# A change to a kernel

A Trainium2 kernel in raw Bass. Each change is traced through the code before it is run; then its result is given, and at the end why.

## The inputs

From the reference program:

~~~python
kernel_name = 'mk_xattn_seq_d1_seqx_r8_1af5b7'
_drawn_inputs = setup_inputs
def setup_inputs(seed: int=0):
    np.random.seed(seed)
    _w = jnp.asarray
    def _rec_inputs():
        import jax
        import jax.numpy as jnp
        _rk = jax.random.key(seed)
        x = -0.0002928 + 1 * jax.random.normal(jax.random.fold_in(_rk, 1), (16, 100, 128), jnp.float32)
        _lenS = 100 - jax.random.randint(jax.random.fold_in(_rk, 7), (16,), 0, max(1, 100 // 4) + 1, jnp.int32)
        _lenS2 = 1444 - jax.random.randint(jax.random.fold_in(_rk, 8), (16,), 0, max(1, 1444 // 4) + 1, jnp.int32)
        _ctx_1024P = jax.random.normal(jax.random.fold_in(_rk, 11), (16, 16, 128), jnp.float32)
        _ctx_1024c = jax.random.dirichlet(jax.random.fold_in(_rk, 511), 0.3 * jnp.ones((16,), jnp.float32), (16, 1444))
        _ctx_1024t = jnp.einsum('bsk,bkd->bsd', _ctx_1024c, _ctx_1024P)
        _ctx_1024t = _ctx_1024t * jax.lax.rsqrt(jnp.mean(jnp.square(_ctx_1024t)) + 1e-12) * 0.953939
        ctx_1024 = -1.39393e-06 + 0.999914 * (_ctx_1024t + 0.3 * jax.random.normal(jax.random.fold_in(_rk, 611), (16, 1444, 128), jnp.float32))
        return (x, ctx_1024)
    x, ctx_1024 = _rec_inputs()
    def _L0_xattn_setup():
        import jax, jax.numpy as jnp
        import numpy as np
        NUM_HEADS = 16
        NEG = jnp.float32(-2 ** 32 + 1)
        key = jax.random.key(seed)
        ks = jax.random.split(key, 6)
        B, S, D = (2, 256, 128)
        init = (2.0 / (D + D)) ** 0.5
        return {'queries': jax.random.normal(ks[0], (B, S, D), jnp.float32), 'keys': jax.random.normal(ks[1], (B, S, D), jnp.float32), 'values': jax.random.normal(ks[2], (B, S, D), jnp.float32), 'Wq': jax.random.normal(ks[3], (D, D), jnp.float32) * init, 'bq': jnp.zeros((D,), jnp.float32), 'Wk': jax.random.normal(ks[4], (D, D), jnp.float32) * init, 'bk': jnp.zeros((D,), jnp.float32), 'Wv': jax.random.normal(ks[5], (D, D), jnp.float32) * init, 'bv': jnp.zeros((D,), jnp.float32)}
    _L0_xattn_all = _L0_xattn_setup()
    _L0_xattn_in = {k: v for k, v in _L0_xattn_all.items() if k in ('Wq', 'bq', 'Wk', 'bk', 'Wv', 'bv')}
    del _L0_xattn_all
    return {'x': x, 'ctx_1024': ctx_1024, 'L0_xattn_Wq': _L0_xattn_in['Wq'], 'L0_xattn_bq': _L0_xattn_in['bq'], 'L0_xattn_Wk': _L0_xattn_in['Wk'], 'L0_xattn_bk': _L0_xattn_in['bk'], 'L0_xattn_Wv': _L0_xattn_in['Wv'], 'L0_xattn_bv': _L0_xattn_in['bv']}
def setup_inputs(seed=0):
    import zlib
    import numpy as np
    out = dict(_drawn_inputs(seed))
    spreads = {'L0_xattn_bq': (0.0, 0.8), 'L0_xattn_bk': (0.0, 2.0), 'L0_xattn_bv': (0.0, 0.1)}
    factors = {}
    for name, (base, spread) in spreads.items():
        noise = np.random.default_rng([zlib.crc32(name.encode()), seed]).standard_normal(out[name].shape)
        drawn = base * np.exp(spread * noise) if base else spread * noise
        out[name] = jnp.asarray(drawn.astype(out[name].dtype))
    for name, factor in factors.items():
        out[name] = (out[name] * factor).astype(out[name].dtype)
    return out
~~~

## The kernel

This version passes the check below. Parts that the changes do not touch are left out, as marked.

~~~python
from contextlib import ExitStack
import concourse.bass as bass
from concourse import mybir
F32 = mybir.dt.float32
F32R = mybir.dt.float32r
I32 = mybir.dt.int32
ALU = mybir.AluOpType
ACT = mybir.ActivationFunctionType
AX = mybir.AxisListType
P = 128
BANK = 512
SLOTS = 4
HEADS = 16
QUAD = 4
PAIR = 2
VCOLS = 32
TILE = 64
SCORE_SLOTS = 3
PROB_SLOTS = 6
LEAD = 3
BOUND_LIMIT = 60.0
DEN_FLOOR = 1e-30
WARM_UPS = 9
NEG = float(2 ** 32)
# ... lines 25 to 36 left out
):
    B, SQ, D = x.shape
    SK = ctxT.shape[2]
    DH = D // HEADS
    SCALE = 1.0 / DH ** 0.5
    KT = -(-SK // P)
    SKP = KT * P
    KTILE = -(-SK // KT)
    SKT = KT * KTILE
    QUADS = HEADS // QUAD
    PAIRS = HEADS // PAIR
    HALVES = 2
    HALF_PAIRS = PAIRS // HALVES
    HALF_QUADS = QUADS // HALVES
    UNITS = KT * HALVES
    TILES = P // TILE
    TILE_HEADS = QUAD // TILES
    TCOLS = TILE_HEADS * SQ
    QCOLS = QUAD * SQ
    PCOLS = PAIR * SQ
    VW = D + 1
    VGROUP = 3
    VGROUPS = KT // VGROUP
    KCHUNKS = SKP // BANK
    KPARTS = 4
    KCOLS = SK // KPARTS
    assert KPARTS * KCOLS == SK and KCHUNKS <= KPARTS
    QB = 4
    QGROUPS = B // QB
    assert D == P and DH * QUAD == 32 and VGROUP * VW <= BANK and HALF_PAIRS * VCOLS == P
    assert UNITS % SCORE_SLOTS == 0 and UNITS % PROB_SLOTS == 0 and B % 2 == 0 and B % QB == 0
    assert LEAD == SCORE_SLOTS and UNITS % LEAD == 0
    assert QB * SQ <= BANK and 2 * QB * SQ <= SK and QGROUPS <= QUADS and QCOLS <= BANK and HALVES * PCOLS <= BANK
    SPANS = 4
    SPAN = SQ // SPANS
    assert SPANS * SPAN == SQ and SPAN <= 32 and HALVES * PAIR * SPANS * 32 == BANK and VCOLS == 32
    EARLY_UNITS = VGROUPS // HALF_QUADS
    CYCLE = LEAD
    CYCLES = UNITS // CYCLE
    Q_BANKS = (3, 6, 7, 6)
    K_BANKS = (0, 1, 2)
    V_BANKS = (0, 1, 2, 3)
    Q_SPREAD_BANK = 4
    K_SPREAD_BANKS = (4, 5, 6, 7)
    assert SLOTS * DH == 32 and TILES in (1, HALF_QUADS) and HALF_QUADS * QCOLS == HALF_PAIRS * PCOLS
    BY_COPY = BANK // KTILE * KTILE
    COPY_UNITS = BANK // KTILE * HALVES
    Q_HIGH, Q_LOW, K_HIGH, K_LOW = range(4)
    ctx = ExitStack()
    with ctx:
        def sb(name, shape, dt=F32):
            return ctx.enter_context(nc.sbuf_tensor(name, shape, dt))
        def sem(name):
            return ctx.enter_context(nc.semaphore(name))
        wq_sb = sb("wq_sb", [P, D])
        wk_sb = sb("wk_sb", [P, D])
        wq_mixed = sb("wq_mixed", [P, D])
        wk_mixed = sb("wk_mixed", [P, D])
        wv_sb = sb("wv_sb", [P, VW])
# ... lines 96 to 108 left out
        k_cent = sb("k_cent", [P, SKP])
        k_high = sb("k_high", [P, SK], F32R)
        k_low = sb("k_low", [P, SK], F32R)
        k_parts = sb("k_parts", [P, 2, QUADS, SKT], F32R)
        k_chunk_max = sb("k_chunk_max", [P, KPARTS])
        k_max = sb("k_max", [P, B])
        late_high = sb("late_high", [P, QGROUPS - 1, QB * SQ], F32R)
        late_low = sb("late_low", [P, QGROUPS - 1, QB * SQ], F32R)
        v_biased = sb("v_biased", [P, VGROUPS, VGROUP, D])
        keep = sb("keep", [P, KT])
        values = sb("values", [P, 2, KT, PAIRS, VCOLS])
# ... lines 120 to 126 left out
        flat_mask = sb("flat_mask", [P, QB, SPANS, VCOLS])
# ... lines 128 to 147 left out
        g_x = v_biased[0:SQ, 0, 0, :]
        xT_sb = values[:, 1].rearrange("p a b c -> p (a b c)")[:, 0:B * SQ]
        q_high = k_parts[:, 1, 0, 0:QB * SQ]
        q_low = k_parts[:, 1, 1, 0:QB * SQ]
        psum = ctx.enter_context(nc.psum_tensor("psum", [P, SCORE_SLOTS * HALF_QUADS + 2, BANK], F32))
        scores_ps = psum[:, 0:SCORE_SLOTS * HALF_QUADS, :].rearrange("p (a b) c -> p a b c", b=HALF_QUADS)
# ... lines 154 to 156 left out
        o_last = work_ps.rearrange("p (h j g r) -> p h j g r", h=HALVES, j=PAIR, g=SPANS)
        first_xT_loaded = sem("first_xT_loaded")
        xT_loaded = sem("xT_loaded")
        wq_loaded = sem("wq_loaded")
        bq_loaded = sem("bq_loaded")
        bk_loaded = sem("bk_loaded")
        wk_loaded = sem("wk_loaded")
        wv_loaded = sem("wv_loaded")
        first_keys_loaded = [sem(f"first_keys_loaded{c}") for c in range(KCHUNKS)]
        key_loaded = [sem("even_keys_loaded"), sem("odd_keys_loaded")]
        pads_zeroed = sem("pads_zeroed")
        ones_ready = sem("ones_ready")
        table_loaded = sem("table_loaded")
        wq_permuted = sem("wq_permuted")
        wk_permuted = sem("wk_permuted")
        values_zeroed = sem("values_zeroed")
        ident_ready = sem("ident_ready")
        mask_step = sem("mask_step")
        q_projected = sem("q_projected")
        q_relued = sem("q_relued")
        q_split = sem("q_split")
        base_step = sem("base_step")
        selectors_made = sem("selectors_made")
        first_q_selected = sem("first_q_selected")
        first_q_spread = sem("first_q_spread")
        first_k_selected = sem("first_k_selected")
        first_k_spread = sem("first_k_spread")
        q_replicated = sem("q_replicated")
        rows_picked = sem("rows_picked")
        mask_turned = sem("mask_turned")
        groups_made = sem("groups_made")
        rows_grouped = sem("rows_grouped")
        late_high_ready = sem("late_high_ready")
        late_split = sem("late_split")
        late_replicated = sem("late_replicated")
        q_maxed = sem("q_maxed")
        residual_loaded = [sem("even_residual_loaded"), sem("odd_residual_loaded")]
        first_projected = sem("first_projected")
        first_evacuated = sem("first_evacuated")
        work_filled = sem("work_filled")
        work_free = sem("work_free")
        k_max_ready = sem("k_max_ready")
        first_k_low = sem("first_k_low")
        k_high_ready = sem("k_high_ready")
        k_cent_ready = sem("k_cent_ready")
        k_low_ready = sem("k_low_ready")
# ... lines 203 to 241 left out
        SUMS = 1
        FIRST_WORKS = SUMS + KPARTS + VGROUPS + KPARTS + 1
        WORKS = VGROUPS + KPARTS
        def works_before(b):
            if isinstance(b, int) and b == 0:
                return 0
            skipped = KPARTS if isinstance(b, int) and b == B - 1 else 0
            return FIRST_WORKS + WORKS * (b - 1) - skipped
        def unit_of(b, u):
            if isinstance(b, int) and b == B - 1:
                half, kt = divmod(u, KT)
                return kt, half
            return divmod(u, HALVES)
        def by_spans(ap, b, c):
            return row(ap, b).rearrange("(g r) (h c e) -> c r h g e", r=SPAN, h=HALVES, e=PAIR * DH)[c]
        def store_last(eng, half, pieces):
            eng.wait_ge(out_ready, B + half)
            for c in pieces:
                at = c * VCOLS
                eng.dma_start(by_spans(out, B - 1, c)[:, half], residual[at:at + SPAN, (B - 1) % 2, half]
                              ).then_inc(out_stored, 16)
        def pairs_loop(eng, first, last, body):
            with nc.Fori(0, (last - first) // 2, engines=[eng.engine], hint_back_edge=True) as i:
                for k in range(2):
                    body(first + k + 2 * i, (first + k) % 2)
        def general_path(eng, body, after=lambda: None):
            eng.wait_ge(path_chosen, 1)
            passed = eng.value_load(bounded[0:1, 0:1], min_val=0, max_val=B)
            with eng.If(passed < B):
                with nc.Fori(0, B, engines=[eng.engine]) as b:
                    body(b)
                after()
        def row(ap, b):
            return ap[b] if isinstance(b, int) else ap[bass.ds(b, 1)].rearrange("a p n -> (a p) n")
        block = ctx.enter_context(nc.Block())
        @block.sync
        def _(sp):
            def load_keys(b, parity):
                sp.dma_start(keyT[:, parity, 0:SK], row(ctxT, b)).then_inc(key_loaded[parity], 16)
            def replicate(parity, source, slots, at=0):
                for s in slots:
                    sp.dma_start(k_parts[s:P:SLOTS, parity, :, at:SK].bitcast(F32),
                                 source[:, at:SK].bitcast(F32)).then_inc(k_replicated, 16)
            def spread_keys(b, parity):
                sp.wait_ge(k_high_ready, b + 1)
                replicate(parity, k_high, (0, 2))
                sp.wait_ge(k_low_ready, 2 * b + 1)
                replicate(parity, k_low, (1, 3))
            def load_residual(b, parity):
                for c in range(HALF_PAIRS):
                    at = c * VCOLS
                    sp.dma_start(residual[at:at + SPAN, parity], by_spans(x, b, c)
                                 ).then_inc(residual_loaded[parity], 16)
            def store(b, parity):
                sp.wait_ge(out_ready, b + 1)
                for c in range(HALF_PAIRS):
                    at = c * VCOLS
                    sp.dma_start(by_spans(out, b, c), residual[at:at + SPAN, parity]).then_inc(out_stored, 16)
            sp.dma_start(wk_sb[:], Wk).then_inc(wk_loaded, 16)
            for c in range(KCHUNKS):
                end = min((c + 1) * BANK, SK)
                sp.dma_start(keyT[:, 0, c * BANK:end], ctxT[0][:, c * BANK:end]
                             ).then_inc(first_keys_loaded[c], 16)
            sp.dma_start(wv_sb[:, 0:D], Wv).then_inc(wv_loaded, 16)
            sp.dma_start(bv_sb[:], bv.to_broadcast([P, D])).then_inc(wv_loaded, 16)
            sp.wait_ge(first_keys_loaded[KCHUNKS - 1], 16)
            load_keys(1, 1)
            sp.wait_ge(k_high_ready, 1)
            replicate(0, k_high, (0, 2), BY_COPY)
            sp.wait_ge(k_low_ready, 1)
            replicate(0, k_low, (1, 3), BY_COPY)
            sp.wait_ge(pads_zeroed, 4)
            load_residual(0, 0)
            load_residual(1, 1)
            for ready, count, source, slots in ((q_relued, 2, q_high, (0, 1)), (q_split, 2, q_low, (2, 3))):
                sp.wait_ge(ready, count)
                for n in slots:
                    sp.dma_start(query_rep[n:P:SLOTS, :, 0:QB * SQ].bitcast(F32),
                                 source.bitcast(F32)).then_inc(q_replicated, 16)
            sp.wait_ge(first_evacuated, KCHUNKS + VGROUPS)
            load_keys(2, 0)
            sp.wait_ge(first_q_selected, 1)
            sp.wait_ge(q_replicated, 16 * SLOTS)
            spread_keys(1, 1)
            sp.wait_ge(work_filled, SUMS + KPARTS + VGROUPS)
            load_keys(3, 1)
            sp.wait_ge(scores_ready, UNITS)
# ... lines 329 to 334 left out
            def batch(b, parity, load=True, spread=True):
                store(b - 1, 1 - parity)
                if load:
                    sp.wait_ge(work_filled, works_before(b) + VGROUPS)
                    load_keys(b + 3, 1 - parity)
                sp.wait_ge(out_stored, 16 * HALF_PAIRS * b)
                load_residual(b + 1, 1 - parity)
                if spread:
                    sp.wait_ge(scores_ready, UNITS * (b + 1))
                    spread_keys(b + 2, parity)
            pairs_loop(sp, 1, B - 3, batch)
            batch(B - 3, (B - 3) % 2, load=False)
            batch(B - 2, (B - 2) % 2, load=False, spread=False)
            store(B - 2, B % 2)
            store_last(sp, 0, range(HALF_PAIRS))
            store_last(sp, 1, range(0, HALF_PAIRS, 2))
            sp.wait_ge(out_stored, 16 * HALF_PAIRS * (B + 1))
            def general(b):
                sp.dma_start(g_x, row(x, b)).then_inc(g_x_loaded, 16)
                sp.dma_start(keyT[:, 0, 0:SK], row(ctxT, b)).then_inc(g_loaded, 16)
                sp.wait_ge(g_out_made, b + 1)
                sp.dma_start(row(out, b), g_out).then_inc(g_stored, 16)
            general_path(sp, general, lambda: sp.wait_ge(g_stored, 16 * B))
        @block.gpsimd
        def _(pool):
            nc.gpsimd.memset(quad_base[:], 1.0).then_inc(base_step, 1)
            pool.wait_ge(base_step, 1)
            nc.gpsimd.affine_select(out=quad_base[:], in_=quad_base[:], compare_op=ALU.is_equal, fill=0.0, base=0,
                                    pattern=[[-1, QUADS], [-QUADS, 32]], channel_multiplier=1).then_inc(base_step, 1)
            nc.gpsimd.memset(blockmask[:], 0.0).then_inc(mask_step, 1)
            pool.wait_ge(mask_step, 1)
            for h in range(QUAD):
                nc.gpsimd.memset(blockmask[32 * h:32 * h + 32, h % TILE_HEADS:h % TILE_HEADS + 1], 1.0
                                 ).then_inc(mask_step, 1)
            pool.wait_ge(mask_step, 1 + QUAD)
            nc.gpsimd.memset(keyT[:, :, SK:SKP], 0.0).then_inc(pads_zeroed, 1)
            nc.gpsimd.memset(wv_sb[:, D:VW], 1.0).then_inc(pads_zeroed, 1)
            nc.gpsimd.memset(ident[:], 0.0).then_inc(ident_ready, 1)
            pool.wait_ge(ident_ready, 1)
            nc.gpsimd.affine_select(out=ident[:], in_=ident[:], compare_op=ALU.not_equal, fill=1.0, base=0,
                                    pattern=[[-1, P]], channel_multiplier=1).then_inc(ident_ready, 1)
            pool.wait_ge(ident_ready, 2)
            nc.gpsimd.memset(values[:, 0, :, :, PAIR * DH + 1:], 0.0).then_inc(values_zeroed, 1)
            nc.gpsimd.memset(k_parts[:, :, :, SK:SKT].bitcast(F32), 0.0).then_inc(pads_zeroed, 1)
            nc.gpsimd.memset(residual[:], 0.0).then_inc(pads_zeroed, 1)
            nc.gpsimd.memset(flat_mask[:, :, :, SPAN:], 0.0)
            nc.gpsimd.memset(group_mask[:], 0.0).then_inc(groups_made, 1)
            pool.wait_ge(groups_made, 1)
            for g in range(QGROUPS):
                nc.gpsimd.memset(group_mask[g * VCOLS:(g + 1) * VCOLS, g:g + 1], 1.0).then_inc(groups_made, 1)
            pool.wait_ge(groups_made, 1 + QGROUPS)
            nc.gpsimd.memset(row_pick[:], 1.0).then_inc(rows_picked, 1)
            pool.wait_ge(rows_picked, 1)
            for c in range(HALF_PAIRS):
                rows = slice(c * VCOLS, (c + 1) * VCOLS)
                nc.gpsimd.affine_select(out=row_pick[rows], in_=row_pick[rows], compare_op=ALU.is_equal, fill=0.0,
                                        base=0, pattern=[[0, HALF_PAIRS], [-1, VCOLS]], channel_multiplier=1
                                        ).then_inc(rows_picked, 1)
            pool.wait_ge(rows_picked, 1 + HALF_PAIRS)
            pool.wait_ge(first_evacuated, KCHUNKS + VGROUPS)
            pool.wait_ge(work_filled, SUMS)
            nc.gpsimd.memset(values[:, 1, :, :, PAIR * DH + 1:], 0.0).then_inc(values_zeroed, 1)
        @block.scalar
        def _(act):
            act.dma_start(bk_sb[:], bk.rearrange("(t i) o -> i t o", t=QUADS), allow_slow_non_contiguous=True
                          ).then_inc(bk_loaded, 16)
            act.dma_start(bq_sb[:], bq.rearrange("(t i) o -> i t o", t=QUADS), allow_slow_non_contiguous=True
                          ).then_inc(bq_loaded, 16)
            act.dma_start(xT_sb[:, 0:QB * SQ].rearrange("p (b q) -> p b q", b=QB), xT[:, 0:QB, :]
                          ).then_inc(first_xT_loaded, 16)
            act.dma_start(wq_sb[:], Wq).then_inc(wq_loaded, 16)
            act.dma_start(xT_sb[:, QB * SQ:].rearrange("p (b q) -> p b q", q=SQ), xT[:, QB:, :]
                          ).then_inc(xT_loaded, 16)
            def relu_queries(g):
                act.wait_ge(q_projected, g + 1)
                for target in (queryT[:, g * QB * SQ:(g + 1) * QB * SQ], q_high)[0:2 if g == 0 else 1]:
                    nc.scalar.activation(target, psum[:, Q_BANKS[g], 0:QB * SQ], ACT.Relu, bias=bq_sb[:]
                                         ).then_inc(q_relued, 1)
            act.wait_ge(ones_ready, 1)
            nc.scalar.activation(unused[:], ones[:, 0:1], ACT.Exp).then_inc(table_loaded, 1)
            act.wait_ge(bq_loaded, 16)
            relu_queries(0)
            act.wait_ge(first_q_selected, 1)
            act.wait_ge(mask_step, 1 + QUAD)
            for h in range(TILE_HEADS):
                nc.scalar.activation(query_bd[:, 0, :, h * SQ:(h + 1) * SQ],
                                     psum[:, Q_SPREAD_BANK, 0:QUADS * SQ].rearrange("p (t q) -> p t q", q=SQ),
                                     ACT.Copy, scale=blockmask[:, h:h + 1]).then_inc(first_q_spread, 1)
            for t in range(QUADS):
                act.wait_ge(first_k_selected, t + 1)
                nc.scalar.activation(k_parts[:, 0, t, 0:BY_COPY], psum[:, K_SPREAD_BANKS[t], 0:BY_COPY],
                                     ACT.Copy).then_inc(first_k_spread, 1)
            def batch(b, parity):
                for u in range(UNITS):
                    act.wait_ge(scores_ready, UNITS * b + u + 1)
                    if not isinstance(b, int) or b > 0 or u >= PROB_SLOTS:
                        act.wait_ge(pv_done, UNITS * b + u + 1 - PROB_SLOTS)
                    nc.scalar.activation(probs[0:KTILE, u % PROB_SLOTS],
                                         scores_ps[0:KTILE, u % SCORE_SLOTS, :, 0:QCOLS],
                                         ACT.Exp, scale=SCALE).then_inc(probs_ready, 1)
                    if isinstance(b, int) and b == 0 and u + 1 < QGROUPS:
                        relu_queries(u + 1)
            batch(0, 0)
            pairs_loop(act, 1, B - 1, batch)
            batch(B - 1, 1)
            store_last(act, 1, range(1, HALF_PAIRS, 2))
            def general(b):
                with nc.Fori(0, HEADS, engines=[act.engine]) as h:
                    n = b * HEADS + h
                    act.wait_ge(g_masked, 4 * n + 4)
                    nc.scalar.activation(g_scores[:, 0:SK], g_scores[:, 0:SK], ACT.Exp, bias=g_stat[:, 1:2],
                                         accum_out=g_stat[:, 2:3]).then_inc(g_exped, 1)
            general_path(act, general)
        @block.tensor
        def _(pe):
            def work(index):
                if not isinstance(index, int) or index > 0:
                    pe.wait_ge(work_free, index)
            def project_keys(bank, parity, at, to):
                for m in range(0, P, VCOLS):
                    mm = nc.tensor.matmul(bank[m:m + VCOLS, 0:to - at], wk_mixed[:, m:m + VCOLS],
                                          keyT[:, parity, at:to], start=True, stop=True)
                return mm
            def project_values(bank, parity, g, n):
                at = (g * VGROUP + n) * KTILE
                for m in range(0, KTILE, VCOLS):
                    end = min(m + VCOLS, KTILE)
                    mm = nc.tensor.matmul(bank[m:end, n * VW:(n + 1) * VW],
                                          keyT[:, parity, at + m:at + end], wv_sb[:], start=True, stop=True)
                return mm
            def prepare(b, parity, k, index):
                if k == 0:
                    pe.wait_ge(key_loaded[parity], 8 * (b - parity) + 16 * parity)
                work(index)
                if k < KPARTS:
                    mm = project_keys(work_ps, parity, k * KCOLS, (k + 1) * KCOLS)
                else:
                    for n in range(VGROUP):
                        mm = project_values(work_ps, parity, k - KPARTS, n)
                mm.then_inc(work_filled, 1)
            def sum_queries(index):
                work(index)
                pe.wait_ge(q_relued, QGROUPS)
                for g in range(QGROUPS):
                    mm = nc.tensor.matmul(work_ps[g * VCOLS:(g + 1) * VCOLS, 0:QB * SQ], ones[:, 0:VCOLS],
                                          xT_sb[:, g * QB * SQ:(g + 1) * QB * SQ], start=True, stop=True)
                mm.then_inc(work_filled, 1)
            def pick_rows(index):
                work(index)
                pe.wait_ge(rows_picked, 1 + HALF_PAIRS)
                pe.wait_ge(rows_grouped, 1)
                nc.tensor.matmul(work_ps[:, 0:SPANS * B], row_pick[:].rearrange("p c r -> p (c r)"),
                                 group_rows[:].rearrange("p g n -> p (g n)"), start=True, stop=True
                                 ).then_inc(work_filled, 1)
# ... lines 489 to 509 left out
            def value_products(b, parity, u):
                kt, half = unit_of(b, u)
                last = isinstance(b, int) and b == B - 1
                if isinstance(b, int) and b == 0:
                    if u == 0:
                        pe.wait_ge(q_relued, 1 + QGROUPS)
                    if half == 0:
                        pe.wait_ge(v_ready, 1 + kt + 1)
# ... lines 518 to 533 left out
            NEXT, AFTER = 1, 2
            ROWS = -1
            KEYS = tuple((c, AFTER) for c in range(KPARTS))
            VALUES = tuple((KPARTS + g, NEXT) for g in range(VGROUPS))
            SIDE_WORK = tuple((step,) for step in VALUES + KEYS)
            FIRST_SIDE_WORK = (((0, NEXT),), ((1, NEXT), (2, NEXT)), ((3, NEXT), VALUES[0]), VALUES[1:2],
                               VALUES[2:3], (VALUES[3], KEYS[0]), KEYS[1:3], (KEYS[3], (ROWS, NEXT)))
            LAST_SIDE_WORK = ((),) * CYCLES
            assert CYCLES == len(SIDE_WORK) == len(FIRST_SIDE_WORK) == len(LAST_SIDE_WORK)
            def batch(b, parity, first=False, last=False, keys=True):
                used = SUMS if first else works_before(b)
                side = FIRST_SIDE_WORK if first else LAST_SIDE_WORK if last else SIDE_WORK
                def next_scores(u):
                    if u < UNITS:
                        scores(b, parity, u)
                    elif not last:
                        scores(b + 1, 1 - parity, u - UNITS)
                def side_work(step):
                    nonlocal used
                    k, ahead = step
                    if k == ROWS:
                        pick_rows(used)
                        used = used + 1
                    elif keys or ahead == NEXT:
                        prepare(b + ahead, (parity + ahead) % 2, k, used)
                        used = used + 1
                for cycle in range(CYCLES):
                    units = range(cycle * CYCLE, (cycle + 1) * CYCLE)
                    early = 0 if first and cycle == 0 else max(len(side[cycle]) - 1, 0)
                    for step in side[cycle][:early]:
                        side_work(step)
                    for u in units:
                        next_scores(u + LEAD)
                    for step in side[cycle][early:]:
                        side_work(step)
                    if last and cycle == 1:
                        check_batches(used)
                    if last and cycle == 2:
                        count_batches()
                    for u in units:
                        value_products(b, parity, u)
                return used
            def check_batches(used):
                pe.wait_ge(selectors_ready, 1)
                work(used)
                pe.wait_ge(bound_made, 1)
                nc.tensor.matmul(work_ps[0:B, 0:HEADS], bound_terms[:], head_sum[:], start=True, stop=True)
                pe.wait_ge(kept_counted, B)
                nc.tensor.matmul(work_ps[0:B, HEADS:HEADS + 1], kept_keys[0:KTILE], ones[0:KTILE, 0:1],
                                 start=True, stop=True).then_inc(checks_summed, 1)
            def count_batches():
                pe.wait_ge(check_step, 4)
                nc.tensor.matmul(work_ps[0:1, 0:1], batch_checks[:, 3:4], ones[0:B, 0:1],
                                 start=True, stop=True).then_inc(checks_summed, 1)
            def project_queries(g):
                nc.tensor.matmul(psum[:, Q_BANKS[g], 0:QB * SQ], wq_mixed[:], xT_sb[:, g * QB * SQ:(g + 1) * QB * SQ],
                                 start=True, stop=True).then_inc(q_projected, 1)
            def first_scores(u):
                if u < EARLY_UNITS:
                    pe.wait_ge(first_evacuated, KCHUNKS + (u + 1) * HALF_QUADS)
                scores(0, 0, u)
            def select(bank, t, high, low, high_kind, low_kind):
                nc.tensor.matmul(bank, selectors[:, t, high_kind], high, start=True, stop=False)
                return nc.tensor.matmul(bank, selectors[:, t, low_kind], low, start=False, stop=True)
            pe.wait_ge(ones_ready, 1)
            for _ in range(WARM_UPS):
                nc.tensor.matmul(psum[:, Q_SPREAD_BANK, 0:P], ones[:], ones[:], start=True, stop=True)
            pe.wait_ge(wk_permuted, 1)
            for c in range(KCHUNKS):
                if c == KCHUNKS - 1:
                    pe.wait_ge(wq_permuted, 1)
                    pe.wait_ge(first_xT_loaded, 16)
                    project_queries(0)
                pe.wait_ge(first_keys_loaded[c], 16)
                project_keys(psum[:, K_BANKS[c], :], 0, c * BANK, min((c + 1) * BANK, SK)).then_inc(first_projected, 1)
            def first_values(g):
                if g < KCHUNKS:
                    pe.wait_ge(first_evacuated, g + 1)
                else:
                    pe.wait_ge(q_relued, 2)
                for n in range(VGROUP):
                    mm = project_values(psum[:, V_BANKS[g], :], 0, g, n)
                mm.then_inc(first_projected, 1)
            def select_keys():
                pe.wait_ge(first_k_low, 1)
                pe.wait_ge(first_q_spread, TILE_HEADS)
                for t in range(QUADS):
                    select(psum[:, K_SPREAD_BANKS[t], :], t, k_high[:, 0:BANK], k_low[:, 0:BANK],
                           K_HIGH, K_LOW).then_inc(first_k_selected, 1)
            pe.wait_ge(wv_loaded, 32)
            pe.wait_ge(pads_zeroed, 2)
            first_values(0)
            first_values(1)
            pe.wait_ge(selectors_made, 1)
            pe.wait_ge(q_split, 1)
            for t in range(QUADS):
                mm = select(psum[:, Q_SPREAD_BANK, t * SQ:(t + 1) * SQ], t, q_high[:, 0:SQ], q_low[:, 0:SQ],
                            Q_HIGH, Q_LOW)
            mm.then_inc(first_q_selected, 1)
            first_values(2)
            first_values(3)
            select_keys()
            pe.wait_ge(xT_loaded, 16)
            for u in range(LEAD):
                first_scores(u)
                if u + 1 == QGROUPS - 1:
                    pe.wait_ge(q_relued, QGROUPS - 1)
                project_queries(u + 1)
            sum_queries(0)
            pe.wait_ge(pads_zeroed, 3)
            pe.wait_ge(ident_ready, 2)
            batch(0, 0, first=True)
            pairs_loop(pe, 1, B - 3, batch)
            batch(B - 3, (B - 3) % 2)
            batch(B - 2, (B - 2) % 2, keys=False)
            used = batch(B - 1, 1, last=True)
            def general(b):
                pe.wait_ge(g_loaded, 16 * (b + 1))
                for c in range(KCHUNKS):
                    nc.tensor.matmul(psum[:, c, :], wk_mixed[:], keyT[:, 0, c * BANK:(c + 1) * BANK],
                                     start=True, stop=True)
                    nc.tensor.matmul(psum[:, KCHUNKS + c, :], ones[:], keyT[:, 0, c * BANK:(c + 1) * BANK],
                                     start=True, stop=True).then_inc(g_projected, 1)
                pe.wait_ge(g_keys_made, 3 * (b + 1))
# ... lines 658 to 661 left out
                with nc.Fori(0, HEADS, engines=[pe.engine]) as h:
                    n = b * HEADS + h
                    pe.wait_ge(g_prepared, 2 * (b + 1))
                    pe.wait_ge(g_query_made, n + 1)
                    for c in range(KCHUNKS):
                        mm = nc.tensor.matmul(psum[0:SQ, c, :], g_query, g_keys[:, c * BANK:(c + 1) * BANK],
                                              start=True, stop=True)
                    mm.then_inc(g_scored, 1)
                    pe.wait_ge(g_exped, n + 1)
                    for kt in range(KT):
                        c, m = divmod(kt, BANK // P)
                        mm = nc.tensor.transpose(psum[:, KCHUNKS + c, m * P:m * P + SQ],
                                                 g_scores[:, kt * P:(kt + 1) * P], ident[0:SQ, 0:SQ])
                    mm.then_inc(g_transposed, 1)
# ... lines 676 to 683 left out
        def _(dve):
            v = nc.vector
            def read_keys(b, c, index, before=True):
                step = KCOLS if before else BANK
                at, to = c * step, min((c + 1) * step, SK)
                filled, free, bank = (work_filled, work_free, work_ps) if before else \
                    (first_projected, first_evacuated, psum[:, K_BANKS[c], :])
                if c == 0 and before:
                    dve.wait_ge(k_high_ready, b)
                    dve.wait_ge(k_cent_ready, b)
                dve.wait_ge(filled, index + 1)
                v.tensor_scalar(k_raw[:, at:to], bank[:, 0:to - at], bk_sb[:], None,
                                ALU.add, ALU.max, accum_out=k_chunk_max[:, c:c + 1]).then_inc(free, 1)
            def of_batch(ap, b):
                return ap[:, b:b + 1] if isinstance(b, int) else ap[:, bass.ds(b, 1)]
            def max_keys(b, used, before=True):
                dve.wait_ge(work_free if before else first_evacuated, used)
                v.tensor_reduce(of_batch(k_max, b), k_chunk_max[:, 0:KPARTS if before else KCHUNKS],
                                AX.X, ALU.max).then_inc(k_max_ready, 1)
                dve.wait_ge(k_max_ready, 2 * b + 1)
                v.tensor_scalar(of_batch(k_max, b), of_batch(k_max, b), 0.0, None, ALU.max
                                ).then_inc(k_max_ready, 1)
                dve.wait_ge(k_max_ready, 2 * b + 2)
            def center_keys(target, b, done):
                v.tensor_scalar(target[:, 0:SK], k_raw[:, 0:SK], 0.0, of_batch(k_max, b), ALU.max, ALU.subtract
                                ).then_inc(done, 1)
            def low_keys(done, at=slice(0, SK)):
                v.tensor_tensor(k_low[:, at], k_cent[:, at], k_high[:, at].bitcast(F32), ALU.subtract
                                ).then_inc(done, 1)
            def bound_scores():
                v.tensor_reduce(q_max[:], queryT[:].rearrange("p (b q) -> p b q", b=B), AX.X, ALU.max
                                ).then_inc(q_maxed, 1)
                dve.wait_ge(q_maxed, 1)
                dve.wait_ge(k_max_ready, 2 * B)
                v.tensor_tensor(bound_terms[:], k_max[:], q_max[:], ALU.mult).then_inc(bound_made, 1)
            def read_values(b, g, index, before=True):
                filled, free, bank = (work_filled, work_free, work_ps) if before else \
                    (first_projected, first_evacuated, psum[:, V_BANKS[g], :])
                dve.wait_ge(filled, index + 1)
                work = bank[0:KTILE, 0:VGROUP * VW].rearrange("p (n w) -> p n w", w=VW)
                v.tensor_scalar(keep[0:KTILE, g * VGROUP:(g + 1) * VGROUP], work[:, :, D], 0.0, None, ALU.not_equal
                                ).then_inc(keep_ready, 1)
                v.tensor_tensor(v_biased[0:KTILE, g], work[:, :, 0:D],
                                bv_sb[0:KTILE].unsqueeze(1).to_broadcast([KTILE, VGROUP, D]), ALU.add
                                ).then_inc(free, 1)
            def mask_values(b, parity, g, index, before=True):
                dve.wait_ge(keep_ready, VGROUPS * b + g + 1)
                dve.wait_ge(work_free if before else first_evacuated, index + 1)
                for n in range(VGROUP):
                    kt = g * VGROUP + n
                    v.tensor_scalar(values[0:KTILE, parity, kt, :, 0:PAIR * DH],
                                    v_biased[0:KTILE, g, n].rearrange("p (a w) -> p a w", w=PAIR * DH),
                                    0.0, keep[0:KTILE, kt:kt + 1], ALU.max, ALU.mult).then_inc(v_ready, 1)
            def finish_values(b, parity, g, index):
                read_values(b, g, index)
                mask_values(b, parity, g, index)
            def finish_keep(b, parity):
                v.tensor_copy(values[0:KTILE, parity, :, :, PAIR * DH],
                              keep[0:KTILE].unsqueeze(2).to_broadcast([KTILE, KT, PAIRS])).then_inc(v_ready, 1)
                at = slice(b, b + 1) if isinstance(b, int) else bass.ds(b, 1)
                v.tensor_reduce(kept_keys[0:KTILE, at], keep[0:KTILE], AX.X, ALU.add).then_inc(kept_counted, 1)
            def spread_queries(b, parity):
                src = query_rep[:, :, b * SQ:(b + 1) * SQ] if isinstance(b, int) else \
                    query_rep[:, :, bass.ds(b * SQ, SQ)]
                for t in range(QUADS):
                    ins = v.tensor_tensor(
                        query_bd[:, parity, t, :].rearrange("p (h q) -> p h q", h=TILE_HEADS),
                        src[:, t].bitcast(F32).unsqueeze(1).to_broadcast([P, TILE_HEADS, SQ]),
                        blockmask[:].unsqueeze(2).to_broadcast([P, TILE_HEADS, SQ]), ALU.mult)
                ins.then_inc(qbd_ready, 1)
            def turn_outputs(b):
                dve.wait_ge(pv_done, UNITS * (b + 1))
                v.transpose(turned[:].rearrange("p h j g w -> p (h j g w)"), o_ps).then_inc(o_copied, 1)
# ... lines 757 to 797 left out
            def split_keys(b, used):
                max_keys(b, used)
                turn_outputs(b - 2)
                dve.wait_ge(k_replicated, 16 * SLOTS * b)
                center_keys(k_high, b, k_high_ready)
                center_keys(k_cent, b, k_cent_ready)
            def finish_keys(b, part):
                if part == 0:
                    dve.wait_ge(k_high_ready, b + 1)
                    dve.wait_ge(k_cent_ready, b + 1)
                    low_keys(k_low_ready, slice(0, SK // 2))
                else:
                    low_keys(k_low_ready, slice(SK // 2, SK))
            def first_batch():
                mask_queries(0)
                used = SUMS
                for c in range(KPARTS):
                    read_keys(1, c, used + c)
                used = used + KPARTS
                max_keys(1, used)
                dve.wait_ge(first_k_selected, QUADS)
                dve.wait_ge(k_replicated, 16 * SLOTS)
                center_keys(k_high, 1, k_high_ready)
                read_values(1, 0, used)
                center_keys(k_cent, 1, k_cent_ready)
                dve.wait_ge(values_zeroed, 2)
                mask_values(1, 1, 0, used)
                finish_keys(1, 0)
                read_values(1, 1, used + 1)
                finish_keys(1, 1)
                mask_values(1, 1, 1, used + 1)
                finish_values(1, 1, 2, used + 2)
                finish_values(1, 1, 3, used + 3)
                finish_keep(1, 1)
                dve.wait_ge(mask_step, 1 + QUAD)
                dve.wait_ge(q_replicated, 16 * SLOTS)
                spread_queries(1, 1)
                used = used + VGROUPS
                read_keys(2, 0, used)
                turn_mask()
                high_queries()
                read_keys(2, 1, used + 1)
                read_keys(2, 2, used + 2)
                low_late_queries()
                read_keys(2, 3, used + 3)
                used = used + KPARTS
                read_rows(used)
                split_keys(2, used)
            def batch(b, parity, last=False, keys=True):
                used = works_before(b)
                if last:
                    finish_outputs(b - 1, 1 - parity)
                    return
                for g in range(VGROUPS):
                    finish_values(b + 1, 1 - parity, g, used + g)
                    if g < 2:
                        finish_keys(b + 1, g)
                    elif g == 2:
                        finish_outputs(b - 1, 1 - parity)
                if not isinstance(b, int) or b + 1 >= QB:
                    dve.wait_ge(late_replicated, 16 * SLOTS)
                spread_queries(b + 1, 1 - parity)
                finish_keep(b + 1, 1 - parity)
                used = used + VGROUPS
                if keys:
                    for c in range(KPARTS):
                        read_keys(b + 2, c, used + c)
                    split_keys(b + 2, used + KPARTS)
                else:
                    bound_scores()
                    sum_heads()
                    turn_outputs(b)
            def mask_queries(index):
                dve.wait_ge(work_filled, index + 1)
                v.tensor_scalar(flat_mask[:, :, :, 0:SPAN],
                                work_ps[:, 0:QB * SQ].rearrange("p (b g r) -> p b g r", g=SPANS, r=SPAN), 0.0, None,
                                ALU.not_equal).then_inc(work_free, 1)
            def turn_mask():
                dve.wait_ge(work_free, SUMS)
                dve.wait_ge(pads_zeroed, 4)
                v.transpose(turned[:].rearrange("p h j g w -> p (h j g w)"),
                            flat_mask[:].rearrange("p b g w -> p (b g w)")).then_inc(mask_turned, 1)
                dve.wait_ge(mask_turned, 1)
                dve.wait_ge(groups_made, 1 + QGROUPS)
                v.tensor_tensor(group_rows[:], turned_mask[:, :, 0].unsqueeze(1).to_broadcast([P, QGROUPS, B]),
                                group_mask[:].unsqueeze(2).to_broadcast([P, QGROUPS, B]), ALU.mult
                                ).then_inc(rows_grouped, 1)
            def read_rows(index):
                dve.wait_ge(work_filled, index + 1)
                v.tensor_copy(row_mask[:], work_ps[:, 0:SPANS * B].rearrange("p (b g) -> p g b", g=SPANS)
                              ).then_inc(work_free, 1)
            def low_first_queries(at):
                v.tensor_tensor(q_low[:, at], queryT[:, at], q_high[:, at].bitcast(F32), ALU.subtract
                                ).then_inc(q_split, 1)
            def high_queries():
                dve.wait_ge(q_relued, 1 + QGROUPS)
                v.tensor_copy(late_high[:].rearrange("p g n -> p (g n)"), queryT[:, QB * SQ:]
                              ).then_inc(late_high_ready, 1)
            def low_late_queries():
                dve.wait_ge(late_high_ready, 1)
                v.tensor_tensor(late_low[:].rearrange("p g n -> p (g n)"), queryT[:, QB * SQ:],
                                late_high[:].rearrange("p g n -> p (g n)").bitcast(F32), ALU.subtract
                                ).then_inc(late_split, 1)
            def sum_heads():
                dve.wait_ge(selectors_made, 1)
                v.tensor_reduce(head_sum[:].rearrange("p (t j) -> p t j", t=QUADS),
                                selectors[:, :, Q_HIGH, :, 0].bitcast(F32).rearrange("p t (j d) -> p t j d", d=DH),
                                AX.X, ALU.add).then_inc(selectors_ready, 1)
            def mix_columns(target, source, done):
                v.tensor_copy(target[:].rearrange("d (i t) -> d i t", t=QUADS),
                              source[:].rearrange("d (t i) -> d i t", t=QUADS)).then_inc(done, 1)
            v.memset(ones[:], 1.0).then_inc(ones_ready, 1)
            v.memset(selectors[:].bitcast(F32), 0.0).then_inc(selectors_zeroed, 1)
            dve.wait_ge(base_step, 2)
            dve.wait_ge(selectors_zeroed, 1)
            dve.wait_ge(wk_loaded, 16)
            mix_columns(wk_mixed, wk_sb, wk_permuted)
            for kind, copies in ((Q_HIGH, slice(0, 2)), (Q_LOW, slice(2, 4)),
                                 (K_HIGH, slice(0, SLOTS, 2)), (K_LOW, slice(1, SLOTS, 2))):
                ins = v.tensor_copy(selectors[:, :, kind, :, copies],
                                    quad_base[:].unsqueeze(3).to_broadcast([P, QUADS, 32, 2]))
            ins.then_inc(selectors_made, 1)
            dve.wait_ge(wq_loaded, 16)
            mix_columns(wq_mixed, wq_sb, wq_permuted)
            dve.wait_ge(bk_loaded, 16)
            for c in range(KCHUNKS):
                read_keys(0, c, c, False)
            dve.wait_ge(q_relued, 2)
            low_first_queries(slice(0, SQ))
            max_keys(0, KCHUNKS, False)
            center_keys(k_high, 0, k_high_ready)
            center_keys(k_cent, 0, k_cent_ready)
            dve.wait_ge(k_high_ready, 1)
            dve.wait_ge(k_cent_ready, 1)
            low_keys(first_k_low, slice(0, BANK))
            dve.wait_ge(wv_loaded, 32)
            for g in range(VGROUPS):
                read_values(0, g, KCHUNKS + g, False)
                if g == 1:
                    low_keys(k_low_ready, slice(BANK, SK))
            dve.wait_ge(values_zeroed, 1)
            dve.wait_ge(keep_ready, VGROUPS)
            finish_keep(0, 0)
            for g in range(VGROUPS):
                mask_values(0, 0, g, KCHUNKS + g, False)
            low_first_queries(slice(SQ, QB * SQ))
            first_batch()
            batch(1, 1)
            batch(2, 0)
            pairs_loop(dve, 3, B - 3, batch)
            batch(B - 3, (B - 3) % 2)
            batch(B - 2, (B - 2) % 2, keys=False)
            batch(B - 1, 1, last=True)
            dve.wait_ge(checks_summed, 1)
# ... lines 952 to 964 left out
            def flat(ap, parts=P):
                return ap.rearrange("p (c n) -> p c n", n=BANK)
            def general(b):
                at = bass.ds(b, 1)
                dve.wait_ge(g_projected, KCHUNKS * (b + 1))
                v.tensor_scalar(flat(g_keys[:]), psum[:, 0:KCHUNKS, :], bk_sb[:], 0.0, ALU.add, ALU.max
                                ).then_inc(g_keys_made, 1)
# ... lines 972 to 1023 left out
def kernel(**inputs):
# ... lines 1025 to 1040 left out
    args = [nc.dram_tensor(f"in_{name}", value.shape, mybir.dt.from_np(value.dtype), kind="ExternalInput").ap()
            for name, value in arrays.items()]
    args.append(nc.dram_tensor("out", a["x"].shape, F32, kind="ExternalOutput").ap())
# ... lines 1044 to 1047 left out
~~~

## The check

Each version is built for the chip and then run in the instruction-level simulator with its race detector on. The run must end, and the outputs must be finite and agree with the reference within bounds. A version can fail by a data race, a semaphore race, a deadlock, NaN or inf, wrong values, a read of memory that it has not written, or a refusal by the build. The simulator fills memory that was never written with NaN and refuses most reads of bytes that still belong to an earlier tile.

## Change 1, to the kernel above

~~~diff
--- before.py
+++ after.py
@@ -80,6 +80,7 @@
     K_SPREAD_BANKS = (4, 5, 6, 7)
     assert SLOTS * DH == 32 and TILES in (1, HALF_QUADS) and HALF_QUADS * QCOLS == HALF_PAIRS * PCOLS
     BY_COPY = BANK // KTILE * KTILE
+    LATE_QUERIES = {1: (1,), 2: (2, 3)}
     COPY_UNITS = BANK // KTILE * HALVES
     Q_HIGH, Q_LOW, K_HIGH, K_LOW = range(4)
     ctx = ExitStack()
@@ -400,11 +401,9 @@
                           ).then_inc(bk_loaded, 16)
             act.dma_start(bq_sb[:], bq.rearrange("(t i) o -> i t o", t=QUADS), allow_slow_non_contiguous=True
                           ).then_inc(bq_loaded, 16)
+            act.dma_start(wq_sb[:], Wq).then_inc(wq_loaded, 16)
             act.dma_start(xT_sb[:, 0:QB * SQ].rearrange("p (b q) -> p b q", b=QB), xT[:, 0:QB, :]
                           ).then_inc(first_xT_loaded, 16)
-            act.dma_start(wq_sb[:], Wq).then_inc(wq_loaded, 16)
-            act.dma_start(xT_sb[:, QB * SQ:].rearrange("p (b q) -> p b q", q=SQ), xT[:, QB:, :]
-                          ).then_inc(xT_loaded, 16)
             def relu_queries(g):
                 act.wait_ge(q_projected, g + 1)
                 for target in (queryT[:, g * QB * SQ:(g + 1) * QB * SQ], q_high)[0:2 if g == 0 else 1]:
@@ -412,6 +411,10 @@
                                          ).then_inc(q_relued, 1)
             act.wait_ge(ones_ready, 1)
             nc.scalar.activation(unused[:], ones[:, 0:1], ACT.Exp).then_inc(table_loaded, 1)
+            act.wait_ge(first_keys_loaded[KCHUNKS - 1], 16)
+            act.wait_ge(first_xT_loaded, 16)
+            act.dma_start(xT_sb[:, QB * SQ:].rearrange("p (b q) -> p b q", q=SQ), xT[:, QB:, :]
+                          ).then_inc(xT_loaded, 16)
             act.wait_ge(bq_loaded, 16)
             relu_queries(0)
             act.wait_ge(first_q_selected, 1)
@@ -432,8 +435,9 @@
                     nc.scalar.activation(probs[0:KTILE, u % PROB_SLOTS],
                                          scores_ps[0:KTILE, u % SCORE_SLOTS, :, 0:QCOLS],
                                          ACT.Exp, scale=SCALE).then_inc(probs_ready, 1)
-                    if isinstance(b, int) and b == 0 and u + 1 < QGROUPS:
-                        relu_queries(u + 1)
+                    if isinstance(b, int) and b == 0 and u in LATE_QUERIES:
+                        for g in LATE_QUERIES[u]:
+                            relu_queries(g)
             batch(0, 0)
             pairs_loop(act, 1, B - 1, batch)
             batch(B - 1, 1)
@@ -600,12 +604,11 @@
                 nc.tensor.matmul(psum[:, Q_SPREAD_BANK, 0:P], ones[:], ones[:], start=True, stop=True)
             pe.wait_ge(wk_permuted, 1)
             for c in range(KCHUNKS):
-                if c == KCHUNKS - 1:
-                    pe.wait_ge(wq_permuted, 1)
-                    pe.wait_ge(first_xT_loaded, 16)
-                    project_queries(0)
                 pe.wait_ge(first_keys_loaded[c], 16)
                 project_keys(psum[:, K_BANKS[c], :], 0, c * BANK, min((c + 1) * BANK, SK)).then_inc(first_projected, 1)
+            pe.wait_ge(wq_permuted, 1)
+            pe.wait_ge(first_xT_loaded, 16)
+            project_queries(0)
             def first_values(g):
                 if g < KCHUNKS:
                     pe.wait_ge(first_evacuated, g + 1)
@@ -630,15 +633,17 @@
                 mm = select(psum[:, Q_SPREAD_BANK, t * SQ:(t + 1) * SQ], t, q_high[:, 0:SQ], q_low[:, 0:SQ],
                             Q_HIGH, Q_LOW)
             mm.then_inc(first_q_selected, 1)
+            select_keys()
             first_values(2)
+            first_scores(0)
             first_values(3)
-            select_keys()
+            first_scores(1)
             pe.wait_ge(xT_loaded, 16)
-            for u in range(LEAD):
-                first_scores(u)
-                if u + 1 == QGROUPS - 1:
-                    pe.wait_ge(q_relued, QGROUPS - 1)
-                project_queries(u + 1)
+            project_queries(1)
+            first_scores(2)
+            project_queries(2)
+            pe.wait_ge(q_relued, QGROUPS - 1)
+            project_queries(3)
             sum_queries(0)
             pe.wait_ge(pads_zeroed, 3)
             pe.wait_ge(ident_ready, 2)
@@ -813,6 +818,10 @@
                 used = SUMS
                 for c in range(KPARTS):
                     read_keys(1, c, used + c)
+                    if c == 0:
+                        turn_mask()
+                    elif c == 1:
+                        high_queries()
                 used = used + KPARTS
                 max_keys(1, used)
                 dve.wait_ge(first_k_selected, QUADS)
@@ -829,13 +838,11 @@
                 finish_values(1, 1, 2, used + 2)
                 finish_values(1, 1, 3, used + 3)
                 finish_keep(1, 1)
+                used = used + VGROUPS
+                read_keys(2, 0, used)
                 dve.wait_ge(mask_step, 1 + QUAD)
                 dve.wait_ge(q_replicated, 16 * SLOTS)
                 spread_queries(1, 1)
-                used = used + VGROUPS
-                read_keys(2, 0, used)
-                turn_mask()
-                high_queries()
                 read_keys(2, 1, used + 1)
                 read_keys(2, 2, used + 2)
                 low_late_queries()
@@ -917,15 +924,16 @@
                 ins = v.tensor_copy(selectors[:, :, kind, :, copies],
                                     quad_base[:].unsqueeze(3).to_broadcast([P, QUADS, 32, 2]))
             ins.then_inc(selectors_made, 1)
-            dve.wait_ge(wq_loaded, 16)
-            mix_columns(wq_mixed, wq_sb, wq_permuted)
             dve.wait_ge(bk_loaded, 16)
             for c in range(KCHUNKS):
                 read_keys(0, c, c, False)
+                if c == 0:
+                    dve.wait_ge(wq_loaded, 16)
+                    mix_columns(wq_mixed, wq_sb, wq_permuted)
+            max_keys(0, KCHUNKS, False)
+            center_keys(k_high, 0, k_high_ready)
             dve.wait_ge(q_relued, 2)
             low_first_queries(slice(0, SQ))
-            max_keys(0, KCHUNKS, False)
-            center_keys(k_high, 0, k_high_ready)
             center_keys(k_cent, 0, k_cent_ready)
             dve.wait_ge(k_high_ready, 1)
             dve.wait_ge(k_cent_ready, 1)
~~~

### Trace

1. The hunks in order.
 - `LATE_QUERIES = {1: (1,), 2: (2, 3)}` is new.
 - The scalar queue loads `wq_sb` before the first part of `xT_sb`. The rest of `xT_sb` is loaded later, behind `first_keys_loaded[2]` and `first_xT_loaded`.
 - In scalar batch 0, relu 1 follows unit 1, and relus 2 and 3 follow unit 2 (`q_relued`, banks 6, 7, 6).
 - On tensor, `project_queries(0)` (bank 3) moves behind all three key chunks.
 - On tensor, `select_keys()` (banks 4 to 7) moves ahead of `first_values(2)`. Scores 0 and 1 interleave with values 2 and 3, and `project_queries(1..3)` are respaced.
 - In `first_batch`, `turn_mask()` and `high_queries()` move up behind `read_keys(1, 0)` and `read_keys(1, 1)`. `read_keys(2, 0)` moves ahead of `spread_queries(1, 1)`.
 - In the vector prologue, the `wq` mix follows `read_keys(0, 0)`. `max_keys` and `k_high` precede `low_first_queries`.

2. Sizes: B=16, SQ=100, SK=1444, KT=12, KTILE=121, QUADS=4, KCHUNKS=3, KPARTS=4, QGROUPS=4, UNITS=24, LEAD=3, EARLY_UNITS=2, SPAN=25. Score slot s uses banks 2s and 2s+1.

3. Scalar loads: can the new waits block? Both semaphores come from DMAs issued without waiting on scalar work; the SP key loads come right after `wk_sb`. The late load writes columns 400 to 1599 of `xT_sb`, and tensor waits `xT_loaded` 16 before `project_queries(1)`. `values[:, 1]` underneath is next written by the Pool memset behind `work_filled` 1, which follows `sum_queries`. This holds.

4. Vector prologue against tensor. `read_keys(0, 0)` needs `first_projected` 1, which needs only `wk_permuted` and chunk 0. Then `wq_permuted` is raised, which tensor awaits only after chunk 2. Vector waits `q_relued` 2 after `k_high`; scalar relu 0 needs `q_projected` 1, given after chunk 2 and `wq_permuted`. `max_keys` waits `first_evacuated` 3, so `k_raw` is complete before `center_keys`. No cycle forms.

5. Tensor prologue, banks and counts.
 - Values 0 and 1 wait `first_evacuated` 1 and 2.
 - `select_keys` waits `first_k_low` and `first_q_spread` 2, so bank 4 has been read out. `first_k_low` is raised before the vector loop over values, so that loop cannot hold it up.
 - `first_values(2)` takes bank 2 after evacuation 3.
 - `first_scores(0)` waits `first_evacuated` 5 and takes banks 0 and 1.
 - `first_values(3)` takes bank 3 after `q_relued` 2.
 - `first_scores(1)` waits 7, given by reads of values 2 and 3, both already issued.
 The body of `scores` is partly left out, so its own waits are not judged.

6. Late queries. Is there a cycle through `q_relued`? Scalar runs exp 0, exp 1, then relu 1 on `q_projected` 2; tensor issues that after score 1. This brings `q_relued` to 3. Tensor meanwhile issues score 2 and project 2, then passes the wait of 3 and projects group 3 into bank 6, which relu 1 has read. Scalar exp 2, relu 2 (`q_relued` 4) and relu 3 (5) follow. `sum_queries` needs 4. The counts meet.

7. `project_queries(1)` writes bank 6, which also holds key spread t=2 that scalar copies out. It now comes after scores 0 and 1, where earlier it came after score 0 only, so any wait carried by `scores` covers it at least as well.

8. `read_keys(2, 0)` before `spread_queries(1, 1)`: it needs key step `KEYS[0]`, done in cycle 5 of batch 0. Batch 1 scores, which would need `qbd_ready`, begin at u+3=24, in cycle 7. No deadlock there.

9. `turn_mask()` moved. It reads all of `flat_mask`: `v.transpose(turned..., flat_mask[:].rearrange(...))`, 4·4·32 = 512 columns. Columns 0 to 24 of each span come from `mask_queries` on vector, covered by `work_free` 1. Columns 25 to 31 come from Pool: `nc.gpsimd.memset(flat_mask[:, :, :, SPAN:], 0.0)`, which has no `then_inc`. Which wait covers that memset before the transpose?

10. Pool order around it: memset `residual` raises `pads_zeroed` to 4; then the `flat_mask` memset; then `group_mask`, raising `groups_made` to 1, and so on. `turn_mask` waits `pads_zeroed` 4, raised by the instruction ahead of the `flat_mask` memset, so it says nothing of the memset. `groups_made` 5 is later than the memset, but it is awaited after the transpose.

11. Earlier vector waits on Pool: `base_step` 2 and `values_zeroed` 1, both raised before the memset. In the old place, `dve.wait_ge(values_zeroed, 2)` stood ahead of `turn_mask`. That count comes from Pool's last memset, behind the Pool waits on `groups_made` and `rows_picked`, so it followed the `flat_mask` memset. The move puts `turn_mask` right after `read_keys(1, 0)`, before that wait.

12. Does an indirect path remain? `read_keys(1, 0)` needs `work_filled` 2 from tensor cycle 0. Tensor by then has waited `pads_zeroed` 3 and `ident_ready` 2, both earlier on Pool; `rows_picked` is awaited only in `pick_rows`, in cycle 7. Scalar waits `mask_step` 5, also earlier. SP's Pool wait in its printed lines is `pads_zeroed` 4. No printed chain reaches a Pool increment later than the memset. The Trainium skill describes the engines as independent processors that synchronize only through semaphores, and calls unsynced access to the same memory a real hazard. So the Pool write and the vector read of the pad columns are unordered.

13. `high_queries()` moved: it waits `q_relued` 5 and writes `late_high`, its own buffer. `turned` is next rewritten by `turn_outputs(0)` in `split_keys(2, ...)`, later on vector. `rows_grouped` merely comes earlier. Nothing else fails.

14. Weighing: one fault stands, the unordered `flat_mask` pad memset against the moved transpose. In time the memset probably lands well before, so values would likely be right and nothing would read unwritten bytes. The race detector judges order, though, not timing. A data race on `flat_mask` is the forecast, with residual doubt only from unseen waits in `scores` or `value_products`.

Verdict before the run: it fails with a data race (chance of passing: 14 in 100).

### Result

The version failed with a data race.

~~~text
RaceCondition: Single-core race (core 0)
READ(flat_mask) without proper synchronization with prior op WRITE(flat_mask) which is Pool instruction #20, but this READ is only synchronized with Pool instructions through #19.
Prior Instruction I-359 :  PL Memset out=[dt.float32@flat_mask_set+25:[[512, 128], [32, 16], [1, 7]]] mode=Const constant=0 
Current Instruction I-3258 : DVE StreamTranspose wait:S[pads_zeroed]>=4 out=[dt.float32@turned_set:[[512, 128], [1, 512]]] in=[dt.float32@flat_mask_set:[[512, 128], [1, 512]]]  update:S[mask_turned]++1
~~~

## Trying a fix

Step 11 found this fault: the unsynchronized READ is the moved StreamTranspose I-3258 with `pads_zeroed` >= 4, covering Pool through #19; the prior WRITE is Memset I-359, Pool #20. Awaiting `groups_made` 5 before the transpose covers #20 without adding an increment.

~~~diff
--- before.py
+++ after.py
@@ -883,8 +883,8 @@
                 dve.wait_ge(work_free, SUMS)
                 dve.wait_ge(pads_zeroed, 4)
+                dve.wait_ge(groups_made, 1 + QGROUPS)
                 v.transpose(turned[:].rearrange("p h j g w -> p (h j g w)"),
                             flat_mask[:].rearrange("p b g w -> p (b g w)")).then_inc(mask_turned, 1)
                 dve.wait_ge(mask_turned, 1)
-                dve.wait_ge(groups_made, 1 + QGROUPS)
                 v.tensor_tensor(group_rows[:], turned_mask[:, :, 0].unsqueeze(1).to_broadcast([P, QGROUPS, B]),
                                 group_mask[:].unsqueeze(2).to_broadcast([P, QGROUPS, B]), ALU.mult
~~~

Pool raises `groups_made` only after the `flat_mask` memset, so count 5 orders that write before the transpose. Pool reaches 5 before its waits on `first_evacuated` and `work_filled`, so no cycle forms. No count changes. `group_mask` stays covered. The residual risk is a second fault behind this stop, most likely in the rearranged tensor prologue, where the waits inside `scores` are not printed. Chance of passing: 86 in 100.

The patched version passed the check.

The run confirms that awaiting `groups_made` 5 before the transpose is enough in the simulator; the patched version was not run on a chip. It cures the fault and keeps the early `turn_mask()`. It gives up the transpose's possible overlap with the `group_mask` memsets, which only the following multiply needs. A semaphore raised by the pad memset itself and awaited there would keep that overlap. The run does not prove any hunk alone.

## Why change 1 failed

A wait covers a write on another engine only if its count cannot be reached without the increment of that write's own instruction or of a later one ordered behind it. The rule comes from the message and from the Trainium skill's overview page: engines run in parallel and only semaphores order them, so unsynced access to the same memory is a real hazard.

Before the change, `dve.wait_ge(values_zeroed, 2)` in `first_batch` protected the transpose, although `turn_mask` did not name it. On a chip nothing would hold the moved transpose back from stale pads. Whether the memset would in practice land first is not run.

The trace in hindsight. The forecast was right. Steps 9 to 12 decided it, and they hold. Recounted: 4·4·32 = 512 columns, pads 25 to 31, seven per span, as the message's `[1, 7]` shows. Step 12's search for an indirect path rested on printed waits, with `scores` and `value_products` partly unseen; the message settles that no hidden wait covered the read. The patched version settles the doubts over the respaced projections and the moved loads, as far as the simulator goes. That the memset "probably lands well before" is a guess, not run.

To carry over. When a read is moved earlier on its engine, list the waits it used to stand behind, and check that one still awaited covers each writer's own instruction, above all a write with no increment whose neighbour carries the semaphore.
